# A change to a kernel

A Trainium2 kernel in raw Bass. Each change is traced through the code before it is run; then its result is given, and at the end why.

## The inputs

From the reference program:

~~~python
kernel_name = 'mk_conv_preact_d2_conv_nchw256_r4_c5e8cd'
~~~

The reference program's inputs, by name, type and shape:

~~~text
x: float32 [32, 64, 28, 28]
L0_conv_w1: float32 [256, 64, 3, 3]
L0_conv_bn1_scale: float32 [256]
L0_conv_bn1_bias: float32 [256]
L0_conv_bn1_mean: float32 [256]
L0_conv_bn1_var: float32 [256]
L0_conv_w2: float32 [256, 64, 3, 3]
L0_conv_bn2_scale: float32 [256]
L0_conv_bn2_bias: float32 [256]
L0_conv_bn2_mean: float32 [256]
L0_conv_bn2_var: float32 [256]
L0_conv_lambdas: float32 [4]
L1_conv_masks: float32 [8, 128, 128]
L1_conv_conv_w: float32 [1, 3, 7, 7]
L1_conv_in_gamma: float32 [64]
L1_conv_in_beta: float32 [64]
~~~

## The kernel

This version passes the check below. Parts that the changes do not touch are left out, as marked.

~~~python
from contextlib import ExitStack
import numpy as np
import concourse.bass as bass
from concourse import mybir
ALU = mybir.AluOpType
ACT = mybir.ActivationFunctionType
AX_X = mybir.AxisListType.X
F32 = mybir.dt.float32
BF16 = mybir.dt.bfloat16
F16 = mybir.dt.float16
P = 128
B, C, H, W = 32, 64, 28, 28
HW = H * W
HALF = HW // 2
RH = H // 2
NT = B // 2
G = 4
PW = W + 2
PAD = (H + 2) * PW
PADX = PAD + 32
KS = 5
CH = 4
CP = CH * W
NJ = H // CH
MB, MH, MW = 8, 128, 128
KW = 7
NCH = 3
EPS = 1e-5
ROUND = 1.5 * 2.0 ** 23
SHIFT = 2.0 ** 11
IMG = 2046.0
REACH = 600.0
SELECTED = 5.0
K_PAIR = 0
K_JOIN = K_PAIR + P
K_ROUND = K_JOIN + P
K_EPS = K_ROUND + 2
K_FIRST = K_EPS + 1
K_ID = K_FIRST
K_MEAN = K_ID + P
K_FOLD = K_MEAN + 2
K_SEL = K_FOLD + P
K_RH = K_SEL + 64
K_RW = K_RH + H
K_SCALE = K_RW + CH * CP
K_N = K_SCALE + 1
Q_SCALE, Q_BIAS, Q_MEAN, Q_VAR, Q_LAM, Q_GAMMA, Q_BETA, Q_N = 0, 4, 8, 12, 16, 18, 19, 20
LAST_SKEW = 7
STEPS = NT + LAST_SKEW
CLEARED = 5
CHAIN3 = 9
FIRST_LOOP = 10
class Pair:
    def __init__(self, h, off):
        self.known = isinstance(h, int)
        self.h, self.off = h, off
        self.t = h * 2 + off if off else h * 2
        self.half = h + off // 2 if off // 2 else h
        self.par = off % 2
    def runs(self):
        return not self.known or 0 <= self.t < NT
def wait(eng, sem, count):
    if isinstance(count, int) and count <= 0:
        return
    eng.wait_ge(sem, count)
UNITS = ["c2_0", "c1_0", "c2_1", "join", "c1_1", "y"]
SKEW = {"join": 0, "c1": 1, "c2": 2, "y": 3}
def unit_slot(name):
    return UNITS.index(name) % 3
def unit_before(k, name):
    back, pos = 0, UNITS.index(name)
    while True:
        pos -= 3
        if pos < 0:
            pos, back = pos + len(UNITS), back + 1
        if k is not None and k - back < 0:
            return None
        other = UNITS[pos]
        if k is None or 0 <= k - back - SKEW[other.split("_")[0]] < NT:
            return back, other
def build(nc, x, w1, w2, par, scale1, masks, att_w, cst, sel, out):
    x_v = x.rearrange("(t i) c h w -> t (i c) (h w)", i=2)
    out_v = out.rearrange("(t i) c h w -> t (i c) (h w)", i=2)
    m_dram = nc.dram_tensor("mask_rows", (B, HW), F32, kind="Internal").ap()
    a_dram = nc.dram_tensor("attention_rows", (B, HW), F32, kind="Internal").ap()
    m_group = m_dram.rearrange("(g b) (j n) -> g j b n", b=4, n=CP)
    a_group = a_dram.rearrange("(g b) (j n) -> g j b n", b=4, n=CP)
    ctx = ExitStack()
    with ctx:
        def sb(name, shape, dt):
            return ctx.enter_context(nc.sbuf_tensor(name, shape, dt))
        def sem(name):
            return ctx.enter_context(nc.semaphore(name))
        X = sb("X", [P, NT, HW], F32)
# ... lines 95 to 97 left out
        E = sb("E", [P, PADX], F16)
        R = sb("R", [P, 2, 2, PAD], F16)
# ... lines 100 to 104 left out
        RD = sb("RD", [P, 2, 2, 2, HW], F16)
        acc0 = sb("acc0", [P, 2, HW], F32)
        mask_b = sb("mask_b", [P, 2, HW], F32)
        diag = sb("diag", [P, 2, P + 2], F32)
        att_b = sb("att_b", [P, 2, HW], F32)
        red = sb("red", [CP, NCH, NJ + 2, 4], F32)
        att_s = sb("att_s", [4 * NJ, CP], F32)
        bnst = sb("bnst", [P, 3, 2, 6], F32)
        mv1 = sb("mv1", [P, 2, 2], F32)
        mv2 = sb("mv2", [P, 2, 2], F32)
        mv3 = sb("mv3", [P, 2, 2], F32)
        nm1 = sb("nm1", [P, 2], F32)
        ve1 = sb("ve1", [P, 2], F32)
        r1 = sb("r1", [P, NT], F32)
        b1 = sb("b1", [P, 2], F32)
        dm = sb("dm", [P, 2], F32)
        nm2 = sb("nm2", [P, NT], F32)
        ve2 = sb("ve2", [P, 2], F32)
        r2p = sb("r2p", [P, 2], F32)
        r2 = sb("r2", [P, NT], F32)
        tmp3 = sb("tmp3", [P, 7], F32)
        sc3 = sb("sc3", [P, 2], F32)
        bi3 = sb("bi3", [P, 2], F32)
        tmp = sb("tmp", [P, 4], F32)
        w1t = sb("w1t", [P, KS, 2 * P], F16)
        join_w = sb("join_w", [P, P], F16)
        w2t = sb("w2t", [P, 2, 9, 64], BF16)
        wa = sb("wa", [P, 2, 3, 64], BF16)
        cs = sb("cs", [P, K_N], F32)
        atw = sb("atw", [CH * KW, NCH * 3 * CH], F32)
        band = sb("band", [CP, NCH * 3 * CH, W], F32)
        prm = sb("prm", [P, Q_N], F32)
        pv = sb("pv", [P, 4], F32)
        rs = sb("rs", [P, 4], F32)
        inv = sb("inv", [P, 4], F32)
        shf = sb("shf", [P, 4], F32)
        ainv = sb("ainv", [P, 2], F32)
        near = sb("near", [P, 2], F32)
        at_near = sb("at_near", [P, 2], F32)
        thr = sb("thr", [P, 2], F32)
        alpha = sb("alpha", [P, 2], F32)
        rest = sb("rest", [P, 2, 2], F32)
        part = sb("part", [P, 3, 2], BF16)
        kap = sb("kap", [P, 2], F32)
        kaps = sb("kaps", [P, 1], F32)
        beta = sb("beta", [P, 1], F32)
        g5 = sb("g5", [P, 2], F32)
        mhalf = sb("mhalf", [P, 4], F32)
        mh = sb("mh", [MW, MB, H], F32)
        mhw = sb("mhw", [CP, MB + 2, NJ], F32)
        mlo = sb("mlo", [CP, MB, NJ], F32)
        mT = sb("mT", [CP, B, NJ], F32)
        mR = sb("mR", [CP, 2, CP], F32)
        def late(t, n, rows=P):
            return o[0:rows, :, :].rearrange("p t n -> p (t n)")[:, t * HW:t * HW + n]
        w1f = late(4, KS * 2 * P)
        w2f = late(6, 2 * 9 * 64)
        mfull = late(8, MB * MW, MH).rearrange("p (b w) -> p b w", w=MW)
        selz = late(10, W * CP, CH * KW).rearrange("p (w n) -> p w n", n=CP)
        scale_f = late(15, 2 * P)
        w1s = ctx.enter_context(nc.sbuf_tensor("w1s", [P, KS, 2 * P], F16))
        scale_s = ctx.enter_context(nc.sbuf_tensor("scale_s", [P, 2 * P], F16))
        w2s = ctx.enter_context(nc.sbuf_tensor("w2s", [P, 2, 9, 64], BF16))
        big = [ctx.enter_context(nc.psum_tensor(f"big{i}", [P, 2, 512], F32)) for i in range(3)]
        small = [ctx.enter_context(nc.psum_tensor(f"small{i}", [P, 512], F32)) for i in range(2)]
        x_in = [sem(f"x_in{i}") for i in range(2)]
        w1_in, w2_in, par_in, cst_in, mask_in, att_in = (
            sem(n) for n in ("w1_in", "w2_in", "par_in", "cst_in", "mask_in", "att_in"))
        cst_rest = sem("cst_rest")
        w1_signs, w1_ready, join_ready = sem("w1_signs"), sem("w1_ready"), sem("join_ready")
        w2_signs, w2_ready, scale_in = sem("w2_signs"), sem("w2_ready"), sem("scale_in")
        cleared, prep, prep_pow, bn1_ready = sem("cleared"), sem("prep"), sem("prep_pow"), sem("bn1_ready")
        mix_ready, beta_ready, beta_sum = sem("mix_ready"), sem("beta_ready"), sem("beta_sum")
        mask_h, mask_hs, mask_hw, mask_mix, mask_turned, mask_rows = (
            sem(n) for n in ("mask_h", "mask_hs", "mask_hw", "mask_mix", "mask_turned", "mask_rows"))
        mask_stored, band_made, band_ready, half_ready = (
            sem(n) for n in ("mask_stored", "band_made", "band_ready", "half_ready"))
        stats1, stats2, stats3 = sem("stats1"), sem("stats2"), sem("stats3")
        local1, local2 = sem("local1"), sem("local2")
        group1, group2 = sem("group1"), sem("group2")
        mean1, mean2 = sem("mean1"), sem("mean2")
        steps1, steps2, steps3 = sem("steps1"), sem("steps2"), sem("steps3")
        var1, var2 = sem("var1"), sem("var2")
        rstd1, rstd2 = sem("rstd1"), sem("rstd2")
        rstd2_kept = sem("rstd2_kept")
        bias1 = sem("bias1")
        signed, joined, packed = sem("signed"), sem("joined"), sem("packed")
        spread = [sem(f"spread{i}") for i in range(2)]
        conv1_done, rounded1, whole1 = sem("conv1_done"), sem("rounded1"), sem("whole1")
        parted1, gated = sem("parted1"), sem("gated")
        conv2_done, rounded2, whole2, split = sem("conv2_done"), sem("rounded2"), sem("whole2"), sem("split")
        acc0_ready, y_done, y_added = sem("acc0_ready"), sem("y_done"), sem("y_added")
        block_relu, x1_ready = sem("block_relu"), sem("x1_ready")
        mask_bc = [sem(f"mask_bc{i}") for i in range(2)]
        u_ready, u_kept, diag_ready, turned, maxed, pooled = (
            sem(n) for n in ("u_ready", "u_kept", "diag_ready", "turned", "maxed", "pooled"))
# ... lines 201 to 205 left out
        def waits_apart(eng, a, *waits):
            if a.known:
                for s, count in waits:
                    wait(eng, s, count)
                return
            counts = [eng.to_reg(count) for _, count in waits]
            eng.wait_ge(cst_in, 16)
            for (s, _), count in zip(waits, counts):
                eng.wait_ge(s, count)
        def attend(eng, a):
            if a.runs():
                eng.wait_ge(u_kept, a.t + 1)
                eng.wait_ge(att_bc[a.par], (a.half + 1) * 32)
                eng.tensor_tensor(o[:, a.t, :], o[:, a.t, :], att_b[:, a.par, :], ALU.mult).then_inc(o_ready, 1)
        def last_sum(eng, a):
            if a.runs():
                eng.wait_ge(fin_relu, a.t + 1)
                eng.tensor_tensor(o[:, a.t, :], o[:, a.t, :], X[:, a.t, :], ALU.add).then_inc(fin_added, 1)
# ... lines 224 to 226 left out
            def load_x(a):
                if not a.runs():
                    return
                waits_apart(sp, a, (x_in[a.par], a.half * 16))
                sp.dma_start(X[:, a.t, :], x_v[a.t]).then_inc(x_in[a.par], 16)
            def spread_signs(a):
                if not a.runs():
                    return
                waits_apart(sp, a, (packed, a.t * 2 + 2), (conv1_done, a.t * 2 - 2))
                src = E[0:64, 0:PAD]
                rows = list(src.ap[0])
                same = bass.AP(src.tensor, src.offset, [rows, [0, 2], [1, PAD]])
                src = E[64:P, 0:PAD]
                moved = bass.AP(src.tensor, src.offset + 1, [list(src.ap[0]), [PW - 1, 2], [1, PAD]])
                sp.dma_start(R[0:64, a.par, :, :], same).then_inc(spread[a.par], 16)
                sp.dma_start(R[64:P, a.par, :, :], moved).then_inc(spread[a.par], 16)
            def load_mask(a):
                if not a.runs():
                    return
                waits_apart(sp, a, (u_ready, a.t - 1))
                for i in range(2):
                    sp.dma_start(mask_b[64 * i:64 * i + 64, a.par, :],
                                 m_dram[a.t * 2 + i].partition_broadcast(64)).then_inc(mask_bc[a.par], 16)
            def store_attention(a):
                if a.par == 0 or not a.runs():
                    return
                waits_apart(sp, a, (sigm, a.half + 1))
                sp.dma_start(a_group[a.half], att_s[:, :]).then_inc(att_stored, 16)
            def load_attention(a):
                if not a.runs():
                    return
                waits_apart(sp, a, (att_stored, (a.half + 1) * 16), (o_ready, a.t - 1))
                for i in range(2):
                    sp.dma_start(att_b[64 * i:64 * i + 64, a.par, :],
                                 a_dram[a.t * 2 + i].partition_broadcast(64)).then_inc(att_bc[a.par], 16)
            def store_out(a):
                if not a.runs():
                    return
                waits_apart(sp, a, (fin_added, a.t + 1))
                sp.dma_start(out_v[a.t], o[:, a.t, :]).then_inc(stored[a.par], 16)
            def step(h, j):
                load_x(Pair(h, j + 2))
                load_mask(Pair(h, j - 3))
                store_attention(Pair(h, j - 5))
                if Pair(h, j - 5).par == 1:
                    load_attention(Pair(h, j - 6))
                    load_attention(Pair(h, j - 5))
                store_out(Pair(h, j - 7))
                spread_signs(Pair(h, j))
# ... lines 276 to 305 left out
        def _(pool):
            pool.memset(mhalf[:, :], -0.5).then_inc(half_ready, 1)
            pool.memset(E[:, :], 0.0).then_inc(cleared, 1)
            pool.wait_ge(half_ready, 1)
            pool.wait_ge(prep, 1)
            pool.tensor_tensor(rs[:, :], pv[:, :], mhalf[:, :], ALU.pow).then_inc(prep_pow, 1)
            def clear_borders():
                flat = S2[:, :, :, :, :].rearrange("p a i q n -> p (a i q) n")
                inside = flat[:, :, 2 * PW - 1:2 * PW + 1]
                sides = bass.AP(inside.tensor, inside.offset, [list(inside.ap[0]), list(inside.ap[1]),
                                                               [PW, H - 1], [1, 2]])
                pool.memset(flat[:, :, 0:PW + 1], 0.0).then_inc(cleared, 1)
                pool.memset(flat[:, :, PAD - PW - 1:PAD], 0.0).then_inc(cleared, 1)
                pool.memset(sides, 0.0).then_inc(cleared, 1)
                pool.memset(red[:, :, :, :], 0.0).then_inc(cleared, 1)
            def power1(a):
                if a.runs():
                    pool.wait_ge(var1, a.t + 1)
                    pool.tensor_tensor(r1[:, bass.ds(a.t, 1)], ve1[:, a.par:a.par + 1], mhalf[:, 0:1],
                                       ALU.pow).then_inc(rstd1, 1)
            def power2(a):
                if not a.runs():
                    return
                pool.wait_ge(var2, a.t + 1)
                wait(pool, diag_ready, a.t - 1)
                wait(pool, rstd2_kept, a.t - 1)
                pool.tensor_tensor(r2p[:, a.par:a.par + 1], ve2[:, a.par:a.par + 1], mhalf[:, 0:1],
                                   ALU.pow).then_inc(rstd2, 1)
                waits_apart(pool, a, (rstd2, a.t + 1), (turned, a.t * 3 - 3))
                pool.tensor_scalar(diag[:, a.par, :], cs[:, K_ID:K_ID + P + 2], r2p[:, a.par:a.par + 1], 1.0,
                                   ALU.mult, ALU.mult).then_inc(diag_ready, 1)
                pool.tensor_copy(r2[:, bass.ds(a.t, 1)], r2p[:, a.par:a.par + 1]).then_inc(rstd2_kept, 1)
            def mask_column(a):
                if not a.runs():
                    return
                wait(pool, mask_mix, 8)
                wait(pool, att_done, a.half)
                pool.tensor_copy(red[:, 2, 1:NJ + 1, 2 * a.par:2 * a.par + 2].rearrange("p j b -> p b j"),
                                 mT[:, bass.ds(a.t * 2, 2), :])\
                    .then_inc(mask_col, 1)
            def add_x(a):
                if a.runs():
                    pool.wait_ge(block_relu, a.t + 1)
                    pool.tensor_tensor(X[:, a.t, :], X[:, a.t, :], acc0[:, a.par, :], ALU.add).then_inc(x1_ready, 1)
            def scale3(a):
# ... lines 351 to 355 left out
                chain = [(tmp3[:, 1:2], tmp3[:, 0:1], tmp3[:, 0:1], ALU.mult),
                         (tmp3[:, 2:3], tmp3[:, 0:1], g5[:, 0:1], ALU.mult),
                         (tmp3[:, 3:4], mv3[:, a.par, 1:2], tmp3[:, 1:2], ALU.mult),
                         (tmp3[:, 4:5], tmp3[:, 3:4], cs[:, K_EPS:K_EPS + 1], ALU.add),
                         (tmp3[:, 5:6], tmp3[:, 4:5], mhalf[:, 0:1], ALU.pow),
                         (sc, tmp3[:, 5:6], tmp3[:, 2:3], ALU.mult),
                         (tmp3[:, 6:7], mv3[:, a.par, 0:1], sc, ALU.mult),
                         (bi, g5[:, 1:2], tmp3[:, 6:7], ALU.subtract)]
                for n, (dst, one, two, op) in enumerate(chain):
                    pool.wait_ge(steps3, a.t * CHAIN3 + n + 1)
                    if n == 2:
                        pool.wait_ge(stats3, a.t * 3 + 3)
                    pool.tensor_tensor(dst, one, two, op).then_inc(steps3, 1)
            def step(h, j):
                add_x(Pair(h, j - 4))
                scale3(Pair(h, j - 7))
                power1(Pair(h, j))
                power2(Pair(h, j - 4))
                mask_column(Pair(h, j - 4))
                last_sum(pool, Pair(h, j - 7))
                attend(pool, Pair(h, j - 6))
            step(0, 0)
            clear_borders()
            pool.wait_ge(cst_rest, 16)
            pool.wait_ge(cleared, CLEARED)
            for k in range(1, FIRST_LOOP):
                step(k // 2, k % 2)
            with pool.Fori(FIRST_LOOP // 2, NT // 2) as h:
                step(h, 0)
                step(h, 1)
            step(NT // 2, 0)
            add_x(Pair(0, 13))
            add_x(Pair(0, 14))
            power2(Pair(0, 13))
            mask_column(Pair(0, 13))
            scale3(Pair(0, 10))
            last_sum(pool, Pair(0, 10))
            power2(Pair(0, 14))
            attend(pool, Pair(0, 11))
            mask_column(Pair(0, 14))
            power2(Pair(0, 15))
            mask_column(Pair(0, 15))
            scale3(Pair(0, 11))
            attend(pool, Pair(0, 12))
            attend(pool, Pair(0, 13))
            scale3(Pair(0, 12))
            scale3(Pair(0, 13))
            last_sum(pool, Pair(0, 11))
            scale3(Pair(0, 14))
            scale3(Pair(0, 15))
        @block.scalar
        def _(act):
            act.dma_start(prm[:, :], par).then_inc(par_in, 16)
            act.dma_start(cs[:, 0:K_FIRST], cst[:, 0:K_FIRST]).then_inc(cst_in, 16)
            act.dma_start(scale_f, scale1.partition_broadcast(P)).then_inc(scale_in, 16)
            act.dma_start(cs[:, K_FIRST:K_N], cst[:, K_FIRST:K_N]).then_inc(cst_rest, 16)
            act.dma_start(mfull, masks.rearrange("b h w -> h b w")).then_inc(mask_in, 16)
            act.dma_start(selz, sel).then_inc(att_in, 16)
            act.dma_start(atw[:, :], att_w).then_inc(att_in, 16)
            def sign_x(a):
                if not a.runs():
                    return
                act.wait_ge(mean1, a.t + 1)
                wait(act, joined, a.t)
                act.activation(signs[:, :], X[:, a.t, :], ACT.Sign, bias=nm1[:, a.par:a.par + 1]).then_inc(signed, 1)
            def pack_signs(a):
                if not a.runs():
                    return
                wait(act, cleared, 1)
                act.wait_ge(joined, a.t + 1)
                b = Pair(a.h, a.off - 1)
                if b.runs():
                    act.wait_ge(spread[b.par], (b.half + 1) * 32)
                for i in range(2):
                    first_at = PW + 1 + i * RH * PW
                    act.activation(E[:, first_at:first_at + RH * PW].rearrange("p (h w) -> p h w", w=PW)[:, :, 0:W],
                                   big[unit_slot("join")][:, i, 0:HALF].rearrange("p (h w) -> p h w", w=W),
                                   ACT.Copy).then_inc(packed, 1)
            def round_sums1(a, q):
                if not a.runs():
                    return
                act.wait_ge(conv1_done, a.t * 2 + q + 1)
                wait(act, whole1, a.t * 2 + q)
                act.activation(round1[:, :].rearrange("p (a n) -> p a n", a=2),
                               big[unit_slot(f"c1_{q}")][:, :, 0:HALF], ACT.Identity,
                               bias=cs[:, K_ROUND:K_ROUND + 1], scale=1.0 / IMG).then_inc(rounded1, 1)
                act.wait_ge(rounded1, a.t * 2 + q + 1)
                wait(act, gated, a.t * 4 + 2 * q - 2)
                act.activation(first[:, q, :], round1[:, :], ACT.Identity, bias=cs[:, K_ROUND + 1:K_ROUND + 2])\
                   .then_inc(whole1, 1)
            def round_sums2(a, i):
                if not a.runs():
                    return
                act.wait_ge(conv2_done, a.t * 2 + i + 1)
                wait(act, whole2, a.t * 2 + i)
                act.activation(round2[:, :].rearrange("p (a n) -> p a n", a=2),
                               big[unit_slot(f"c2_{i}")][:, :, 0:HALF], ACT.Identity,
                               bias=cs[:, K_ROUND:K_ROUND + 1]).then_inc(rounded2, 1)
                act.wait_ge(rounded2, a.t * 2 + i + 1)
                wait(act, y_done, a.t - 1)
                act.activation(RD[:, a.par, i, 0, :], round2[:, :], ACT.Identity,
                               bias=cs[:, K_ROUND + 1:K_ROUND + 2]).then_inc(whole2, 1)
            def start_sum(a):
                if not a.runs():
                    return
                act.wait_ge(bias1, a.t + 1)
                wait(act, x1_ready, a.t - 1)
                act.activation(acc0[:, a.par, :], X[:, a.t, :], ACT.Identity, bias=b1[:, a.par:a.par + 1],
                               scale=r1[:, bass.ds(a.t, 1)]).then_inc(acc0_ready, 1)
            def relu_block(a):
                if a.runs():
                    act.wait_ge(y_added, a.t + 1)
                    act.activation(acc0[:, a.par, :], acc0[:, a.par, :], ACT.Relu).then_inc(block_relu, 1)
            def keep_u(a):
                if a.runs():
                    act.wait_ge(u_ready, a.t + 1)
                    act.activation(o[:, a.t, :], u[:, a.par, :], ACT.Copy).then_inc(u_kept, 1)
            def sigmoid(a):
                if a.par == 0 or not a.runs():
                    return
                act.wait_ge(att_done, a.half + 1)
                wait(act, att_stored, a.half * 16)
                act.activation(att_s[:, :], small[1][0:4 * NJ, 0:CP], ACT.Sigmoid).then_inc(sigm, 1)
            def last_relu(a):
                if not a.runs():
                    return
                act.wait_ge(steps3, (a.t + 1) * CHAIN3)
                act.activation(o[:, a.t, :], o[:, a.t, :], ACT.Relu, bias=bi3[:, a.par:a.par + 1],
                               scale=sc3[:, a.par:a.par + 1]).then_inc(fin_relu, 1)
            def step(h, j):
                relu_block(Pair(h, j - 4))
                round_sums2(Pair(h, j - 2), 0)
                round_sums1(Pair(h, j - 1), 0)
                sign_x(Pair(h, j))
                sigmoid(Pair(h, j - 5))
                last_relu(Pair(h, j - 7))
                round_sums2(Pair(h, j - 2), 1)
                round_sums1(Pair(h, j - 1), 1)
                pack_signs(Pair(h, j))
                start_sum(Pair(h, j - 2))
                keep_u(Pair(h, j - 4))
            sign_x(Pair(0, 0))
            act.wait_ge(w1_in, 16)
            act.activation(w1s[:, :, :].rearrange("p k o -> p (k o)"), w1f, ACT.Sign).then_inc(w1_signs, 1)
            act.wait_ge(scale_in, 16)
            act.activation(scale_s[:, :], scale_f, ACT.Sign).then_inc(w1_signs, 1)
            pack_signs(Pair(0, 0))
            sign_x(Pair(0, 1))
            act.wait_ge(w2_in, 16)
            act.activation(w2s[:, :, :, :].rearrange("p q t o -> p (q t o)"), w2f, ACT.Sign).then_inc(w2_signs, 1)
            round_sums1(Pair(0, 0), 0)
            pack_signs(Pair(0, 1))
            round_sums1(Pair(0, 0), 1)
            for k in range(2, FIRST_LOOP):
                step(k // 2, k % 2)
            with act.Fori(FIRST_LOOP // 2, NT // 2) as h:
                step(h, 0)
                step(h, 1)
            step(NT // 2, 0)
            for stage, t, *unit in (
                    (relu_block, 13), (relu_block, 14), (round_sums2, 15, 0), (keep_u, 13), (start_sum, 15),
                    (round_sums2, 15, 1), (last_relu, 10), (keep_u, 14), (sigmoid, 13), (last_relu, 11),
                    (keep_u, 15), (sigmoid, 15), (last_relu, 12), (last_relu, 13), (last_relu, 14),
                    (last_relu, 15)):
                stage(Pair(0, t), *unit)
        @block.vector
        def _(dve):
            def stats_of(a, n, src, chain, done, mv):
                for i in range(2):
                    dve.bn_stats(bnst[:, n, i, :], src[:, HALF * i:HALF * (i + 1)]).then_inc(chain, 1)
                waits_apart(dve, a, (chain, a.t * 2 + 2))
                dve.bn_aggr(mv[:, a.par, :], bnst[:, n, :, :]).then_inc(done, 1)
            def stats_x(a):
                if not a.runs():
                    return
                waits_apart(dve, a, (x_in[a.par], (a.half + 1) * 16), (local1, a.t), (group1, a.t - 1),
                            (var1, a.t - 1))
                stats_of(a, 0, X[:, a.t, :], stats1, local1, mv1)
            def group_terms(a, n, mv, nm, ps, group, mean, chain, ve, var):
                dve.wait_ge(group, a.t + 1)
                dve.tensor_scalar(nm, ps[:, 0:1], -1.0, None, ALU.mult).then_inc(mean, 1)
                dve.tensor_scalar(tmp[:, n:n + 1], ps[:, 1:2], EPS, None, ALU.add).then_inc(chain, 1)
                dve.wait_ge(mean, a.t + 1)
                dve.tensor_tensor(dm[:, n:n + 1], mv[:, a.par, 0:1], nm, ALU.add).then_inc(chain, 1)
                dve.wait_ge(chain, a.t * 2 + 2)
                dve.scalar_tensor_tensor(ve[:, a.par:a.par + 1], dm[:, n:n + 1], dm[:, n:n + 1], tmp[:, n:n + 1],
                                         ALU.mult, ALU.add).then_inc(var, 1)
            def terms1(a):
                if not a.runs():
                    return
                wait(dve, signed, a.t - 1)
                wait(dve, rstd1, a.t - 1)
                wait(dve, bias1, a.t - 1)
                wait(dve, var1, a.t)
                group_terms(a, 0, mv1, nm1[:, a.par:a.par + 1], small[1], group1, mean1, steps1, ve1, var1)
            def make_bias1(a):
                if not a.runs():
                    return
                dve.wait_ge(rstd1, a.t + 1)
                if a.known and a.t == 0:
                    dve.wait_ge(beta_ready, 1)
                wait(dve, acc0_ready, a.t - 1)
                dve.scalar_tensor_tensor(b1[:, a.par:a.par + 1], nm1[:, a.par:a.par + 1],
                                         r1[:, bass.ds(a.t, 1)], beta[:, :], ALU.mult, ALU.add)\
                   .then_inc(bias1, 1)
            def gates(a, q):
                if not a.runs():
                    return
                dve.wait_ge(whole1, a.t * 2 + q + 1)
                dve.scalar_tensor_tensor(second[:, q, :].rearrange("p (a n) -> p a n", a=2),
                                         first[:, q, :].rearrange("p (a n) -> p a n", a=2), -IMG,
                                         big[unit_slot(f"c1_{q}")][:, :, 0:HALF], ALU.mult, ALU.add)\
                   .then_inc(parted1, 1)
                wait(dve, conv2_done, a.t * 2 - 2)
                for i, sums in enumerate((first, second)):
                    if i == 1:
                        dve.wait_ge(parted1, a.t * 2 + q + 1)
                    dst = S2[:, a.par, i, q, PW + 1:PW + 1 + (H - 1) * PW + W]
                    dst = bass.AP(dst.tensor, dst.offset, [list(dst.ap[0]), [PW, H], [1, W]])
                    dve.tensor_scalar(dst, sums[:, q, :].rearrange("p (h w) -> p h w", w=W), thr[:, q:q + 1], None,
                                      ALU.is_gt).then_inc(gated, 1)
            def split_sums(a, i):
                if not a.runs():
                    return
                dve.wait_ge(whole2, a.t * 2 + i + 1)
                v = big[unit_slot(f"c2_{i}")][:, :, 0:HALF]
                both = RD[:, a.par, i, :, :].rearrange("p k (a n) -> p k a n", a=2)
                dve.tensor_tensor(both[:, 1], both[:, 0], v, ALU.subtract).then_inc(split, 1)
            def finish_block(a):
                if not a.runs():
                    return
                dve.wait_ge(y_done, a.t + 1)
                dve.wait_ge(acc0_ready, a.t + 1)
                y = big[unit_slot("y")][:, :, 0:HALF]
                both = acc0[:, a.par, :].rearrange("p (a n) -> p a n", a=2)
                dve.tensor_tensor(both, y, both, ALU.add).then_inc(y_added, 1)
            def finish_last(a):
                finish_block(a)
                dve.wait_ge(y_added, a.t + 1)
                dve.wait_ge(x1_ready, a.t)
                dve.scalar_tensor_tensor(X[:, a.t, :], acc0[:, a.par, :], 0.0, X[:, a.t, :], ALU.max, ALU.add)\
                   .then_inc(x1_ready, 1)
            def stats_x1(a):
                if not a.runs():
                    return
                waits_apart(dve, a, (x1_ready, a.t + 1), (local2, a.t), (group2, a.t - 1), (var2, a.t - 1))
                stats_of(a, 1, X[:, a.t, :], stats2, local2, mv2)
            def terms2(a):
                if not a.runs():
                    return
                wait(dve, var2, a.t)
                wait(dve, rstd2, a.t - 1)
                group_terms(a, 1, mv2, nm2[:, bass.ds(a.t, 1)], small[0], group2, mean2, steps2, ve2, var2)
            def make_u(a):
                if not a.runs():
                    return
                dve.wait_ge(mask_bc[a.par], (a.half + 1) * 32)
                wait(dve, turned, a.t * 3 - 3)
                wait(dve, u_kept, a.t - 1)
                dve.scalar_tensor_tensor(u[:, a.par, :], X[:, a.t, :], nm2[:, bass.ds(a.t, 1)],
                                         mask_b[:, a.par, :], ALU.add, ALU.mult).then_inc(u_ready, 1)
            def reduce_chunks(a, n):
                if not a.runs():
                    return
                dve.wait_ge(turned, a.t * 3 + n + 1)
                wait(dve, att_done, a.half)
                j0, nj = 3 * n, min(3, NJ - 3 * n)
                ps = small[n % 2][0:CP, 0:nj * (P + 2)].rearrange("p (j m) -> p j m", m=P + 2)
                dst = [red[:, c, 1 + j0:1 + j0 + nj, 2 * a.par:2 * a.par + 2] for c in range(2)]
                dve.tensor_reduce(dst[1], ps[:, :, 0:P].rearrange("p j (i c) -> p j i c", i=2), AX_X, ALU.max)\
                   .then_inc(maxed, 1)
                dve.tensor_copy(dst[0], ps[:, :, P:P + 2]).then_inc(pooled, 1)
            def stats_o(a):
                if not a.runs():
                    return
                waits_apart(dve, a, (o_ready, a.t + 1), (stats3, a.t * 3), (steps3, (a.t - 1) * CHAIN3))
                for i in range(2):
                    dve.bn_stats(bnst[:, 2, i, :], o[:, a.t, HALF * i:HALF * (i + 1)]).then_inc(stats3, 1)
                waits_apart(dve, a, (stats3, a.t * 3 + 2))
                dve.bn_aggr(mv3[:, a.par, :], bnst[:, 2, :, :]).then_inc(stats3, 1)
            def step(h, j):
                reduce_chunks(Pair(h, j - 5), 1)
                reduce_chunks(Pair(h, j - 5), 2)
                stats_x(Pair(h, j))
                stats_o(Pair(h, j - 7))
                terms1(Pair(h, j))
                stats_x1(Pair(h, j - 4))
                split_sums(Pair(h, j - 2), 0)
                make_bias1(Pair(h, j - 1))
                gates(Pair(h, j - 1), 0)
                terms2(Pair(h, j - 4))
                make_u(Pair(h, j - 4))
                split_sums(Pair(h, j - 2), 1)
                reduce_chunks(Pair(h, j - 4), 0)
                gates(Pair(h, j - 1), 1)
                finish_block(Pair(h, j - 3))
            n_prep = [0]
            def link(ins):
                n_prep[0] += 1
                ins.then_inc(prep, 1)
                dve.wait_ge(prep, n_prep[0])
            def scales():
                dve.wait_ge(prep_pow, 1)
                link(dve.tensor_tensor(inv[:, :], prm[:, Q_SCALE:Q_SCALE + 4], rs[:, :], ALU.mult))
                link(dve.tensor_tensor(tmp[:, :], prm[:, Q_MEAN:Q_MEAN + 4], inv[:, :], ALU.mult))
                dve.tensor_tensor(shf[:, :], prm[:, Q_BIAS:Q_BIAS + 4], tmp[:, :], ALU.subtract)\
                   .then_inc(bn1_ready, 1)
            def thresholds():
                dve.wait_ge(bn1_ready, 1)
                link(dve.scalar_tensor_tensor(near[:, :], inv[:, 0:2], -1.0, inv[:, 0:2], ALU.mult, ALU.max))
                link(dve.tensor_scalar(ainv[:, :], near[:, :], 1e-30, None, ALU.max))
                link(dve.reciprocal(near[:, :], ainv[:, :]))
                link(dve.scalar_tensor_tensor(at_near[:, :], shf[:, 0:2], -1.0, near[:, :], ALU.mult, ALU.mult))
                link(dve.tensor_scalar(near[:, :], at_near[:, :], REACH, -REACH, ALU.min, ALU.max))
                link(dve.tensor_scalar(near[:, :], near[:, :], ROUND, ROUND, ALU.add, ALU.subtract))
                link(dve.tensor_tensor(at_near[:, :], near[:, :], ainv[:, :], ALU.mult))
                link(dve.tensor_tensor(at_near[:, :], at_near[:, :], shf[:, 0:2], ALU.add))
                link(dve.tensor_scalar(at_near[:, :], at_near[:, :], 0.0, None, ALU.is_gt))
                link(dve.scalar_tensor_tensor(thr[:, :], near[:, :], 0.5, at_near[:, :], ALU.add, ALU.subtract))
            def sign_weights():
                dve.wait_ge(cst_in, 16)
                dve.tensor_copy(join_w[:, :], cs[:, K_JOIN:K_JOIN + P]).then_inc(join_ready, 1)
                dve.wait_ge(w1_signs, 2)
                for s in range(KS):
                    dve.tensor_tensor(w1t[:, s, :], w1s[:, s, :], scale_s[:, :], ALU.mult).then_inc(w1_ready, 1)
            def mix_scales():
                dve.wait_ge(bn1_ready, 1)
                link(dve.tensor_tensor(kap[:, :], shf[:, 2:4], prm[:, Q_LAM:Q_LAM + 2], ALU.mult))
                dve.tensor_tensor(kaps[:, :], kap[:, 0:1], kap[:, 1:2], ALU.add).then_inc(beta_sum, 1)
                link(dve.tensor_tensor(alpha[:, 0:1], inv[:, 3:4], prm[:, Q_LAM + 1:Q_LAM + 2], ALU.mult))
                link(dve.tensor_scalar(alpha[:, 1:2], inv[:, 2:3], prm[:, Q_LAM:Q_LAM + 1], -SHIFT,
                                       ALU.mult, ALU.mult))
                link(dve.tensor_copy(part[:, 0, :], alpha[:, :]))
                link(dve.tensor_tensor(rest[:, 0, :], alpha[:, :], part[:, 0, :], ALU.subtract))
                link(dve.tensor_copy(part[:, 1, :], rest[:, 0, :]))
                link(dve.tensor_tensor(rest[:, 1, :], rest[:, 0, :], part[:, 1, :], ALU.subtract))
                link(dve.tensor_copy(part[:, 2, :], rest[:, 1, :]))
                link(dve.tensor_scalar(g5[:, :], prm[:, Q_GAMMA:Q_GAMMA + 2], SELECTED, None, ALU.mult))
            def mix_weights():
                for kind in range(2):
                    for n in range(3):
                        dve.tensor_scalar(wa[:, kind, n, :], cs[:, K_SEL:K_SEL + 64],
                                          part[:, n, kind:kind + 1], None, ALU.mult).then_inc(mix_ready, 1)
            def keep_beta():
                dve.wait_ge(beta_sum, 2)
                dve.tensor_copy(beta[:, :], small[0][:, 0:1]).then_inc(beta_ready, 1)
            def scale_w2():
                dve.wait_ge(w2_signs, 1)
                dve.tensor_scalar(w2t[:, :, :, :].rearrange("p q t o -> p (q t o)"),
                                  w2s[:, :, :, :].rearrange("p q t o -> p (q t o)"),
                                  cs[:, K_SCALE:K_SCALE + 1], None, ALU.mult).then_inc(w2_ready, 1)
            def keep_mask_h():
                dve.wait_ge(mask_h, 1)
                dve.tensor_copy(mh[:, :, :].rearrange("p b h -> p (b h)"), small[0][:, 0:MB * H])\
                   .then_inc(mask_hs, 1)
            def mask_work():
                dve.wait_ge(mask_hw, 1)
                ps = small[1][0:CP, 0:MB * NJ].rearrange("p (b j) -> p b j", j=NJ)
                dve.tensor_copy(mhw[:, 1:MB + 1, :], ps).then_inc(mask_hs, 1)
                dve.tensor_copy(mhw[:, 0, :], ps[:, 0, :]).then_inc(mask_hs, 1)
                dve.tensor_copy(mhw[:, MB + 1, :], ps[:, MB - 1, :]).then_inc(mask_hs, 1)
                dve.wait_ge(mask_hs, 4)
                n_r = B // MB
                m_v = mT[:, :, :].rearrange("p (b r) j -> p b r j", r=n_r)
                for r in range(n_r):
                    at = (r + 0.5) / n_r - 0.5
                    lo = 0 if at < 0 else 1
                    hi_w = at + 1 if at < 0 else at
                    dve.tensor_scalar(mlo[:, :, :], mhw[:, lo:lo + MB, :], 1.0 - hi_w, None, ALU.mult)\
                       .then_inc(mask_mix, 1)
                    dve.wait_ge(mask_mix, 2 * r + 1)
                    dve.scalar_tensor_tensor(m_v[:, :, r, :], mhw[:, lo + 1:lo + 1 + MB, :], hi_w, mlo[:, :, :],
                                             ALU.mult, ALU.add).then_inc(mask_mix, 1)
                    dve.wait_ge(mask_mix, 2 * r + 2)
            def keep_mask_rows():
                dve.wait_ge(mask_turned, 1)
                for g in range(2):
                    dve.tensor_copy(mR[:, g, :], small[1][0:CP, CP * g:CP * (g + 1)]).then_inc(mask_rows, 1)
            def keep_band(i):
                dve.wait_ge(band_made, i + 1)
                n = NCH * 3 * CH
                dve.tensor_copy(band[:, :, RH * i:RH * (i + 1)],
                                small[i][0:CP, 0:RH * n].rearrange("p (w c) -> p c w", c=n)).then_inc(band_ready, 1)
            dve.wait_ge(par_in, 16)
            dve.tensor_scalar(pv[:, :], prm[:, Q_VAR:Q_VAR + 4], EPS, None, ALU.add).then_inc(prep, 1)
            n_prep[0] += 1
            stats_x(Pair(0, 0))
            terms1(Pair(0, 0))
            sign_weights()
            stats_x(Pair(0, 1))
            terms1(Pair(0, 1))
            scales()
            thresholds()
            mix_scales()
            keep_mask_h()
            scale_w2()
            dve.wait_ge(cst_rest, 16)
            mix_weights()
            dve.wait_ge(cleared, CLEARED)
            gates(Pair(0, 0), 0)
            keep_beta()
            make_bias1(Pair(0, 0))
            mask_work()
            gates(Pair(0, 0), 1)
            keep_band(0)
            keep_mask_rows()
            stats_x(Pair(0, 2))
            terms1(Pair(0, 2))
            split_sums(Pair(0, 0), 0)
            make_bias1(Pair(0, 1))
            gates(Pair(0, 1), 0)
            split_sums(Pair(0, 0), 1)
            gates(Pair(0, 1), 1)
            keep_band(1)
            for k in range(3, FIRST_LOOP):
                step(k // 2, k % 2)
            with dve.Fori(FIRST_LOOP // 2, NT // 2) as h:
                step(h, 0)
                step(h, 1)
            step(NT // 2, 0)
            for stage, t, *unit in (
                    (reduce_chunks, 12, 1), (reduce_chunks, 12, 2), (stats_o, 10), (finish_block, 14), (stats_x1, 13),
                    (terms2, 13), (make_u, 13), (split_sums, 15, 0), (stats_x1, 14), (reduce_chunks, 13, 0),
                    (reduce_chunks, 13, 1), (reduce_chunks, 13, 2), (split_sums, 15, 1), (terms2, 14), (make_u, 14),
                    (finish_last, 15), (reduce_chunks, 14, 0), (stats_x1, 15), (reduce_chunks, 14, 1),
                    (reduce_chunks, 14, 2), (terms2, 15), (make_u, 15), (stats_o, 11), (reduce_chunks, 15, 0),
                    (reduce_chunks, 15, 1), (reduce_chunks, 15, 2), (stats_o, 12), (stats_o, 13)):
                stage(Pair(0, t), *unit)
            for t in (14, 15):
                attend(dve, Pair(0, t))
                stats_o(Pair(0, t))
            dve.wait_ge(fin_added, 12)
            for t in range(12, NT):
                last_sum(dve, Pair(0, t))
        @block.tensor
        def _(pe):
            def group_stats(a, mv, local, ps, group):
                pe.wait_ge(local, a.t + 1)
                pe.matmul(ps[:, 0:2], cs[:, K_PAIR:K_PAIR + P], mv[:, a.par, :], start=True, stop=True)\
                  .then_inc(group, 1)
            def after_sigmoid(a):
                off = a.step - 5
                b = Pair(a.h, off if off % 2 else off - 1)
                if b.runs():
                    pe.wait_ge(sigm, b.half + 1)
            def stats_x(a):
                if not a.runs():
                    return
                b = Pair(a.h, a.off - 5)
                if b.runs():
                    pe.wait_ge(pooled, b.t * 3 + 2)
                wait(pe, var1, a.t)
                group_stats(a, mv1, local1, small[1], group1)
            def stats_x1(a):
                if not a.runs():
                    return
                b = Pair(a.h, a.off - 1)
                if b.runs():
                    pe.wait_ge(pooled, b.t * 3 + 3)
                group_stats(a, mv2, local2, small[0], group2)
# ... lines 816 to 833 left out
            def join(h, j):
                a = Pair(h, j - SKEW["join"])
                if not a.runs():
                    return
                free_big("join", h, j)
                pe.wait_ge(signed, a.t + 1)
                if a.known and a.t == 0:
                    pe.wait_ge(join_ready, 1)
                for hh in range(2):
                    mm = pe.matmul(big[unit_slot("join")][:, hh, 0:HALF], join_w[:, :],
                                   signs[:, HALF * hh:HALF * (hh + 1)], start=True, stop=True)
                mm.then_inc(joined, 1)
            def window(row0, dy, dx, src):
                at = (row0 + dy) * PW + dx
                return bass.AP(src.tensor, src.offset + at, [list(src.ap[0]), [PW, RH], [1, W]])
            def conv1(h, j, q):
                a = Pair(h, j - SKEW["c1"])
                if not a.runs():
                    return
                free_big(f"c1_{q}", h, j)
                pe.wait_ge(spread[a.par], (a.half + 1) * 32)
                acc = big[unit_slot(f"c1_{q}")]
                taps = [(1, 0, 0), (1, 0, 1), (1, 0, 2), (0, 2, 0), (0, 2, 2)]
                for hh in range(2):
                    for s, (copy, dy, dx) in enumerate(taps):
                        mm = pe.matmul(acc[:, hh, 0:HALF], w1t[:, s, q * P:(q + 1) * P],
                                       window(RH * hh, dy, dx, R[:, a.par, copy, :]),
                                       start=(s == 0), stop=(s == KS - 1))
                mm.then_inc(conv1_done, 1)
# ... lines 863 to 926 left out
            def step(h, j):
                def at(skew):
                    a = Pair(h, j - skew)
                    a.h, a.off, a.step = h, j - skew, j
                    return a
                conv2(h, j, 0)
                stats_x(at(0))
                conv1(h, j, 0)
                attention(at(5))
                conv2(h, j, 1, lambda: stats_x1(at(4)))
                join(h, j)
                conv1(h, j, 1)
                turn(at(4), 0)
                turn(at(4), 1)
                mix(h, j)
                turn(at(4), 2)
            def resize_mask():
                pe.wait_ge(mask_in, 16)
                for b in range(MB):
                    mm = pe.matmul(small[0][:, b * H:(b + 1) * H], mfull[:, b, :], cs[:, K_RH:K_RH + H],
                                   start=True, stop=True)
                mm.then_inc(mask_h, 1)
            def resize_mask_w():
                pe.wait_ge(mask_hs, 1)
                for k in range(CH):
                    mm = pe.matmul(small[1][0:CP, 0:MB * NJ], cs[:, K_RW + CP * k:K_RW + CP * (k + 1)],
                                   mh[:, :, k:H:CH], start=(k == 0), stop=(k == CH - 1))
                mm.then_inc(mask_hw, 1)
            def band_matrices(i):
                pe.wait_ge(att_in, 32)
                n = NCH * 3 * CH
                for w in range(RH):
                    mm = pe.matmul(small[i][0:CP, w * n:(w + 1) * n], selz[:, RH * i + w, :], atw[:, :],
                                   start=True, stop=True)
                mm.then_inc(band_made, 1)
            def turn_mask():
                pe.wait_ge(mask_mix, 8)
                for g in range(2):
                    mm = pe.matmul(small[1][0:CP, CP * g:CP * (g + 1)],
                                   mT[:, 16 * g:16 * g + 16, :].rearrange("p b j -> p (b j)"),
                                   cs[0:CP, K_ID:K_ID + CP], start=True, stop=True)
                mm.then_inc(mask_turned, 1)
            def pair(t, skew):
                a = Pair(0, t)
                a.step = t + skew
                return a
            pe.wait_ge(cst_in, 16)
            stats_x(pair(0, 0))
            join(0, 0)
            stats_x(pair(1, 0))
            pe.wait_ge(cst_rest, 16)
            resize_mask()
            pe.wait_ge(w1_ready, KS)
            conv1(0, 1, 0)
            join(0, 1)
            pe.wait_ge(mask_hs, 1)
            pe.wait_ge(beta_sum, 1)
            pe.matmul(small[0][:, 0:1], cs[:, K_FOLD:K_FOLD + P], kaps[:, :], start=True, stop=True)\
              .then_inc(beta_sum, 1)
            pe.wait_ge(var1, 2)
            resize_mask_w()
            conv1(0, 1, 1)
            pe.wait_ge(beta_ready, 1)
            band_matrices(0)
            turn_mask()
            pe.wait_ge(w2_ready, 1)
            conv2(0, 2, 0)
            pe.wait_ge(mask_rows, 2)
            stats_x(pair(2, 0))
            conv1(0, 2, 0)
            conv2(0, 2, 1)
            conv1(0, 2, 1)
            join(0, 2)
            pe.wait_ge(var1, 3)
            band_matrices(1)
            pe.wait_ge(band_ready, 2)
            pe.wait_ge(mix_ready, 6)
            for k in range(3, FIRST_LOOP):
                step(k // 2, k % 2)
            with pe.Fori(FIRST_LOOP // 2, NT // 2) as h:
                step(h, 0)
                step(h, 1)
            step(NT // 2, 0)
            mix(0, 17, freed=(y_added, 14))
            conv2(0, 17, 0)
            stats_x1(pair(13, 4))
            conv2(0, 17, 1, freed=(y_added, 15))
            for n in range(3):
                turn(pair(13, 4), n)
            stats_x1(pair(14, 4))
            attention(pair(13, 5))
            mix(0, 18)
            for n in range(3):
                turn(pair(14, 4), n)
            stats_x1(pair(15, 4))
            for n in range(3):
                turn(pair(15, 4), n)
            attention(pair(15, 5))
def resize_weights(n_in, n_out):
    f = np.float32
    inv = f(1.0) / f(n_out / n_in)
    kernel = max(inv, f(1.0))
    at = (np.arange(n_out, dtype=f) + f(0.5)) * inv - f(0.5)
    w = np.maximum(f(0), f(1) - np.abs(at[None, :] - np.arange(n_in, dtype=f)[:, None]) / kernel)
    return (w / w.sum(axis=0, keepdims=True)).astype(f)
def constants():
# ... lines 1033 to 1038 left out
    cst[:, K_FOLD:K_FOLD + P] = ch[:, None] % 64 == ch[None, :] % 64
    cst[:, K_SEL:K_SEL + 64] = ch[:, None] % 64 == ch[None, :64]
    cst[:, K_RH:K_RH + H] = resize_weights(MH, H)
    for k in range(CH):
        cst[:, K_RW + CP * k + W * k:K_RW + CP * k + W * (k + 1)] = resize_weights(MW, W)
    cst[:, K_JOIN:K_JOIN + P] = cst[:, K_FOLD:K_FOLD + P] * np.where(ch < 64, IMG, 1.0)[:, None]
    cst[:, K_ROUND], cst[:, K_ROUND + 1], cst[:, K_EPS] = ROUND, -ROUND, EPS
    cst[:, K_SCALE] = np.where(ch < 64, 1.0 / SHIFT, 1.0)
    sel = np.zeros((CH, KW, W, CH, W), np.float32)
# ... lines 1048 to 1051 left out
def kernel(x, L0_conv_w1, L0_conv_bn1_scale, L0_conv_bn1_bias, L0_conv_bn1_mean, L0_conv_bn1_var, L0_conv_w2,
# ... lines 1053 to 1070 left out
    prm[:, Q_GAMMA] = np.tile(np.asarray(L1_conv_in_gamma), 2)
    prm[:, Q_BETA] = np.tile(np.asarray(L1_conv_in_beta), 2)
# ... lines 1073 to 1081 left out
    arrays = {
        "x": np.asarray(x), "w1": w1_l.reshape(P, KS * G * 64), "w2": w2_l, "par": prm, "scale1": np.asarray(L0_conv_bn1_scale),
        "masks": np.asarray(L1_conv_masks), "att_w": att.reshape(CH * KW, NCH * 3 * CH), "cst": cst, "sel": sel,
    }
    nc = bacc.Bacc("TRN2", target_bir_lowering=False, num_devices=1)
    args = {n: nc.dram_tensor(f"in_{n}", a.shape, mybir.dt.from_np(a.dtype), kind="ExternalInput").ap()
            for n, a in arrays.items()}
    out = nc.dram_tensor("out", (B, C, H, W), F32, kind="ExternalOutput").ap()
# ... lines 1090 to 1093 left out
~~~

## The check

Each version is built for the chip and then run in the instruction-level simulator with its race detector on. The run must end, and the outputs must be finite and agree with the reference within bounds. A version can fail by a data race, a semaphore race, a deadlock, NaN or inf, wrong values, a read of memory that it has not written, or a refusal by the build. The simulator fills memory that was never written with NaN and refuses most reads of bytes that still belong to an earlier tile. The race detector takes semaphore waits and drains, with what follows from them, as order. Queue order serves between TensorE's matmuls and transposes, except in the row-tile case below; on another engine it does not order a compute instruction's write after an earlier compute instruction's read, whatever the distance. It also counts as data races, when nothing orders them, two engines on one PSUM bank and 32-partition quadrant, reads included; two matmuls from different row tiles of one tiling mode into one bank and quadrant; and two Pool instructions in which different Q7 cores both read or both write the same 16 partitions, the cores being counted from each operand's start partition. A wait on an engine's compute instruction covers its earlier compute instructions. Most reads of SBUF or PSUM bytes last written under another tensor's name are refused, padding included.

## Change 1, to the kernel above

~~~diff
--- before.py
+++ after.py
@@ -35,13 +35,13 @@
 K_JOIN = K_PAIR + P
 K_ROUND = K_JOIN + P
 K_EPS = K_ROUND + 2
-K_FIRST = K_EPS + 1
+K_RH = K_EPS + 1
+K_FIRST = K_RH + H
 K_ID = K_FIRST
 K_MEAN = K_ID + P
 K_FOLD = K_MEAN + 2
 K_SEL = K_FOLD + P
-K_RH = K_SEL + 64
-K_RW = K_RH + H
+K_RW = K_SEL + 64
 K_SCALE = K_RW + CH * CP
 K_N = K_SCALE + 1
 Q_SCALE, Q_BIAS, Q_MEAN, Q_VAR, Q_LAM, Q_GAMMA, Q_BETA, Q_N = 0, 4, 8, 12, 16, 18, 19, 20
@@ -150,6 +150,7 @@
         beta = sb("beta", [P, 1], F32)
         g5 = sb("g5", [P, 2], F32)
         mhalf = sb("mhalf", [P, 4], F32)
+        idle = sb("idle", [P, 4], F32)
         mh = sb("mh", [MW, MB, H], F32)
         mhw = sb("mhw", [CP, MB + 2, NJ], F32)
         mlo = sb("mlo", [CP, MB, NJ], F32)
@@ -408,10 +409,12 @@
             act.dma_start(prm[:, :], par).then_inc(par_in, 16)
             act.dma_start(cs[:, 0:K_FIRST], cst[:, 0:K_FIRST]).then_inc(cst_in, 16)
             act.dma_start(scale_f, scale1.partition_broadcast(P)).then_inc(scale_in, 16)
+            act.dma_start(mfull, masks.rearrange("b h w -> h b w")).then_inc(mask_in, 16)
             act.dma_start(cs[:, K_FIRST:K_N], cst[:, K_FIRST:K_N]).then_inc(cst_rest, 16)
-            act.dma_start(mfull, masks.rearrange("b h w -> h b w")).then_inc(mask_in, 16)
             act.dma_start(selz, sel).then_inc(att_in, 16)
             act.dma_start(atw[:, :], att_w).then_inc(att_in, 16)
+            act.wait_ge(half_ready, 1)
+            act.activation(idle[:, :], mhalf[:, :], ACT.Sign)
             def sign_x(a):
                 if not a.runs():
                     return
@@ -495,11 +498,11 @@
                 start_sum(Pair(h, j - 2))
                 keep_u(Pair(h, j - 4))
             sign_x(Pair(0, 0))
+            pack_signs(Pair(0, 0))
             act.wait_ge(w1_in, 16)
             act.activation(w1s[:, :, :].rearrange("p k o -> p (k o)"), w1f, ACT.Sign).then_inc(w1_signs, 1)
             act.wait_ge(scale_in, 16)
             act.activation(scale_s[:, :], scale_f, ACT.Sign).then_inc(w1_signs, 1)
-            pack_signs(Pair(0, 0))
             sign_x(Pair(0, 1))
             act.wait_ge(w2_in, 16)
             act.activation(w2s[:, :, :, :].rearrange("p q t o -> p (q t o)"), w2f, ACT.Sign).then_inc(w2_signs, 1)
@@ -673,8 +676,6 @@
                 link(dve.tensor_scalar(at_near[:, :], at_near[:, :], 0.0, None, ALU.is_gt))
                 link(dve.scalar_tensor_tensor(thr[:, :], near[:, :], 0.5, at_near[:, :], ALU.add, ALU.subtract))
             def sign_weights():
-                dve.wait_ge(cst_in, 16)
-                dve.tensor_copy(join_w[:, :], cs[:, K_JOIN:K_JOIN + P]).then_inc(join_ready, 1)
                 dve.wait_ge(w1_signs, 2)
                 for s in range(KS):
                     dve.tensor_tensor(w1t[:, s, :], w1s[:, s, :], scale_s[:, :], ALU.mult).then_inc(w1_ready, 1)
@@ -741,15 +742,16 @@
             n_prep[0] += 1
             stats_x(Pair(0, 0))
             terms1(Pair(0, 0))
+            dve.tensor_copy(join_w[:, :], cs[:, K_JOIN:K_JOIN + P]).then_inc(join_ready, 1)
+            stats_x(Pair(0, 1))
             sign_weights()
-            stats_x(Pair(0, 1))
             terms1(Pair(0, 1))
             scales()
             thresholds()
             mix_scales()
             keep_mask_h()
+            dve.wait_ge(cst_rest, 16)
             scale_w2()
-            dve.wait_ge(cst_rest, 16)
             mix_weights()
             dve.wait_ge(cleared, CLEARED)
             gates(Pair(0, 0), 0)
@@ -974,8 +976,8 @@
             stats_x(pair(0, 0))
             join(0, 0)
             stats_x(pair(1, 0))
+            resize_mask()
             pe.wait_ge(cst_rest, 16)
-            resize_mask()
             pe.wait_ge(w1_ready, KS)
             conv1(0, 1, 0)
             join(0, 1)
~~~

### Trace

1. The hunks, in order.
 - Constants: `K_RH` moves to `K_EPS + 1`, `K_FIRST` becomes `K_RH + H`, and `K_RW` becomes `K_SEL + 64`.
 - SBUF: new `idle`, `[P, 4]` F32.
 - Scalar queue: the `mfull` DMA is issued before the `cst_rest` DMA. A wait on `half_ready` and a Sign from `mhalf` into `idle` are added.
 - Scalar prologue: `pack_signs(Pair(0, 0))` goes ahead of the `w1_in` wait (`E`, `big[0]`, `packed`).
 - `sign_weights`: the `cst_in` wait and the `join_w` copy leave.
 - Vector prologue: the `join_w` copy follows `terms1(Pair(0, 0))`, `stats_x(Pair(0, 1))` precedes `sign_weights`, and the `cst_rest` wait precedes `scale_w2`.
 - Tensor: `resize_mask()` precedes the `cst_rest` wait (`small[0]`, `mask_h`).

2. Column layout. `K_JOIN`=128, `K_ROUND`=256, `K_EPS`=258, `K_RH`=259, `K_FIRST`=287. Then `K_ID`=287, `K_MEAN`=415, `K_FOLD`=417, `K_SEL`=545, `K_RW`=609, `K_SCALE`=1057, `K_N`=1058. The old layout also ends at 259+128+2+128+64+28+448+1 = 1058. Nothing overlaps, and `K_ID:K_ID + P + 2` still ends at `K_FOLD`, so `diag` gets the identity and the two mean columns. The printed assignments of `constants` use the names; its other lines are left out.

3. `idle`. Who writes `mhalf` first? `pool.memset(mhalf[:, :], -0.5).then_inc(half_ready, 1)` is the only increment, so `act.wait_ge(half_ready, 1)` means that write is complete. Nothing precedes that memset on the Pool queue, so the wait ends. Input and output are F32 in SBUF, legal for ScalarE, and `idle` is never read or written again. It holds 16 bytes per partition.

4. Does `resize_mask` read unlanded constants? It reads `mfull` behind `pe.wait_ge(mask_in, 16)` and `cs` columns 259 to 286, inside `cs[:, 0:K_FIRST]`, behind the earlier `pe.wait_ge(cst_in, 16)`. Each semaphore has one DMA, and the Trainium skill's page "DMA: Bandwidth & Descriptors" says the full 16 means all data has landed; no order between the swapped DMAs is needed. `small[0]` has no earlier printed user: the two `stats_x` calls use `small[1]`.

5. Did anyone rely on `mask_h` implying `cst_rest`? Previously `keep_mask_h` brought that to the vector engine, so `scale_w2` could read `K_SCALE`. Now `mask_h` no longer implies it, but `dve.wait_ge(cst_rest, 16)` stands directly before `scale_w2`. `mix_weights` is also behind it. On PE, the `K_FOLD` matmul, `resize_mask_w` (`K_RW`) and `turn_mask` (`K_ID`) follow `pe.wait_ge(cst_rest, 16)`. Pool has its own wait before step 1. The hole opened by the move is filled.

6. The `join_w` copy lost its `cst_in` wait. Can it read early? `terms1(Pair(0, 0))` runs `dve.wait_ge(group, a.t + 1)`, that is `group1` ≥ 1. That increment comes from the PE matmul issued after `pe.wait_ge(cst_in, 16)`. The chain DMA, PE, vector orders columns 128 to 255 before the copy.

7. Vector reorder. `stats_x(Pair(0, 1))` waits `x_in[1]` ≥ 16 and `local1` ≥ 1; its other two counts are 0. The second closes the overwrite of `bnst[:, 0]` against trip 0's `bn_aggr`. It writes `mv1[:, 1]`, not the half `terms1` reads. `terms1(Pair(0, 1))` still waits `var1` ≥ 1 before `tmp` and `dm` are rewritten, and `scales` still follows it.

8. Does the early `pack_signs` close a cycle? It needs `cleared` ≥ 1 (the `E` memset, second on Pool) and `joined` ≥ 1; `Pair(0, -1)` does not run. `join(0, 0)` needs `signed` ≥ 1, already issued by `sign_x`, and `join_ready`, produced before the vector engine waits for `w1_signs`. Scalar then supplies `w1_signs` = 2, vector supplies `w1_ready` = 5, and PE starts `conv1`. PE's `stats_x(pair(1, 0))` needs `local1` = 2, now issued before `sign_weights`, and precedes the `w1_ready` wait, so `group1` = 2 reaches `terms1`. Then `mean1` = 2 frees `sign_x(Pair(0, 1))`, and `signed` = 2 frees `join(0, 1)`.

9. SP's prologue is left out. Could the `w1` load sit behind the first spread? The old scalar order had `w1_in` before `packed`, so such a queue would have hung there; that order loses nothing now. `pack_signs` reads `big[0]` after `joined` and writes `E` after the memset. `free_big`'s body is left out; this move only makes `packed` earlier. Loops `k` = 3 to 9, the `Fori` and the tail are untouched.

10. Weighing: no fault was found. The riskiest new access is `scale_w2` reading column 1057 now that `mask_h` comes early; `dve.wait_ge(cst_rest, 16)` closes it. Next is the `join_w` copy, closed by `group1`. The forecast is a pass.

Verdict before the run: it passes the check (chance of passing: 95 in 100).

### Result

The version passed the check.

## Why change 1 passed

A near version failed with a data race:

~~~text
RaceCondition: Single-core race (core 0)
READ(cs) without proper synchronization with prior op WRITE(cs) that updates cst_rest to 16, but this READ only waited on cst_rest >= 0. The prior op is SDMA packets on HWDGE queue of Activation (qActDynamicHW) engines 0,1,2,3,4,5,6,7,8,9,10,11,12,13,14,15 (#4 on engine 0).
Prior Instruction I-1051 : ACT DMACopy out=[dt.float32@cs_set+287:[[1058, 128], [1, 771]]] in=[dt.float32@in_cst_set+287:[[1058, 128], [1, 771]]] queue=qActDynamicHW mode=Copy oob_is_err=True cce_op=AluOpType.bypass single_packet=False ant_dge_precooked=True  update:S[cst_rest]+=16
[cut]
~~~

From that version to this one:

~~~diff
--- before.py
+++ after.py
@@ -151,4 +151,5 @@
         g5 = sb("g5", [P, 2], F32)
         mhalf = sb("mhalf", [P, 4], F32)
+        idle = sb("idle", [P, 4], F32)
         mh = sb("mh", [MW, MB, H], F32)
         mhw = sb("mhw", [CP, MB + 2, NJ], F32)
@@ -413,4 +414,6 @@
             act.dma_start(selz, sel).then_inc(att_in, 16)
             act.dma_start(atw[:, :], att_w).then_inc(att_in, 16)
+            act.wait_ge(half_ready, 1)
+            act.activation(idle[:, :], mhalf[:, :], ACT.Sign)
             def sign_x(a):
                 if not a.runs():
@@ -748,6 +751,6 @@
             mix_scales()
             keep_mask_h()
+            dve.wait_ge(cst_rest, 16)
             scale_w2()
-            dve.wait_ge(cst_rest, 16)
             mix_weights()
             dve.wait_ge(cleared, CLEARED)
~~~

The weak place is `scale_w2`, which reads `cs[:, K_SCALE:K_SCALE + 1]`, column 1057. That column arrives with the DMA of `cs[:, K_FIRST:K_N]`. The passing kernel before the change ran `scale_w2` ahead of `dve.wait_ge(cst_rest, 16)`, yet it was protected. There `resize_mask()` followed `pe.wait_ge(cst_rest, 16)` on the tensor engine, and `keep_mask_h` waited on `mask_h`, which carried that order to the vector engine.

The change moves `resize_mask()` before the wait, so `mask_h` no longer covers `cst_rest`. In exchange, `dve.wait_ge(cst_rest, 16)` now stands directly before `scale_w2()`.

The near version leaves that wait after `scale_w2()`. Its message blames the write of 771 columns from 287, that is columns 287 to 1057, against a READ of `cs` that "only waited on cst_rest >= 0". The reading instruction is cut off. It is likely the one in `scale_w2`: the only other difference is the `idle` Sign, which does not touch `cs`. The wait's new place removes the race.

The rule comes from the check and the message: a read must be ordered after the DMA's write, here by a wait for its full increment. The Trainium skill's DMA page agrees that only the full 16 means the data has landed.

On a chip. No chip run of this version is shown, and a pass in the simulator leaves that open.

The trace in hindsight. The forecast was right. Step 5 decided it: it saw that `mask_h` had carried `cst_rest` to the vector engine and named the moved wait as the replacement, and step 10 ranked that read first. Recounted: `K_RH` 259, `K_FIRST` 287, `K_SCALE` 1057, `K_N` 1058.

Step 9 rested partly on the left-out SP prologue and the left-out body of `free_big`; step 2 left part of `constants` open. The pass settles for the simulator that the early `pack_signs` makes no deadlock and that the moved constants are filled correctly.

To carry over. When a producer such as `resize_mask()` is moved ahead of a wait, check each engine that received that wait's order only through the producer's semaphore, and see that its first read of the later data is still ordered, by its own wait or by another chain, as `group1` does for the `join_w` copy.
